# Two-phase attention fusion of image tokens and text with class masking

A Trainium2 kernel in raw Bass, and a series of changes to it. Each change is traced through the code, then its result is given.

`first_phase` embeds the image tokens on the tensor engine and then pipelines 16 pairs of batch elements through normalisation, attention, a residual sum, a second normalisation and query and key projections, which go to DRAM as fp16 high and low parts. `class_phase` turns the stored similarity parts into thresholded class rows, and `second_phase` pipelines 32 batch elements through an attention that takes those rows as extra contraction rows. Each engine has its own instruction stream, and `run_steps` emits its stages at fixed lags, with a static prologue and epilogue around an unrolled `Fori`. The sync engine moves data by DMA, the tensor engine writes PSUM, the scalar and vector engines evacuate and normalise it, and the Pool engine clears buffers and computes reciprocal roots. Counted semaphores order the hand-overs between engines within a phase, and some within one engine.

## The inputs

The reference program's inputs, by name, type and shape:

~~~text
x: float32 [32, 96, 96, 3]
txt: float32 [32, 128, 256]
L0_tok_W: float32 [256, 768]
L0_tok_b: float32 [256]
L0_attn_W_Q: float32 [256, 256]
L0_attn_W_K: float32 [256, 256]
L0_attn_W_V: float32 [256, 256]
L0_ffn_g_info: float32 [12, 2, 256]
L0_ffn_W_qkv: float32 [256, 768]
L0_ffn_W_proj: float32 [256, 256]
L0_ffn_b_proj: float32 [256]
~~~

## The kernel

This version passes the check below. Parts that the changes do not touch are left out, as marked.

~~~python
from contextlib import ExitStack
import concourse.bass as bass
from concourse import mybir
F32 = mybir.dt.float32
F16 = mybir.dt.float16
ALU = mybir.AluOpType
ACT = mybir.ActivationFunctionType
AX_X = mybir.AxisListType.X
B, D = 32, 256
NTOK, NTXT = 36, 128
T = NTOK + NTXT
PATCH = 768
H, DH, REG = 16, 16, 5
P = 128
TAIL = T - P
GAP = 64
PT = GAP + TAIL
NPAIR = B // 2
TQ = T + REG
QTAIL = TQ - P
KC = D // P
NE = B * NTOK // P
KE = PATCH // P
EPS = 1e-5
MASKED = -1e30
QUARTER = T // 4
CLASS = 60000.0
KPAD = 192
SHIFT_ROW = 127
C_ID, C_M0, C_MT, C_BB, C_OB = 0, 128, 256, 420, 548
C_REGBIG, C_NREG, C_REG, C_HALF = 612, 653, 694, 735
C_END = 737
def need(eng, sem, count):
    if not isinstance(count, int) or count > 0:
        eng.wait_ge(sem, count)
def upto(count, most):
    return min(count, most) if isinstance(count, int) else count
def run_steps(eng, stages, first, loop_from, loop_to, last, unroll):
    def one(step, t, u):
        for lag, total, emit in stages:
            if t is None:
                n = step - lag
                if 0 <= n < total:
                    emit(n, n % unroll, n // unroll)
            else:
                emit(t * unroll + (u - lag), (u - lag) % unroll, t + (u - lag) // unroll)
    for step in range(first, loop_from):
        one(step, None, 0)
    with eng.Fori(loop_from // unroll, loop_to // unroll) as t:
        for u in range(unroll):
            one(None, t, u)
    for step in range(loop_to, last):
        one(step, None, 0)
def fusion_program(nc, xt, txt, w_tok, b_tok, a_wqt, a_wkt, a_wv, f_wqkv, f_wqt, f_g, f_wp, f_bp, consts, consts16, out):
    scratch = {
        "h_tok": nc.dram_tensor("h_tok", (B * NTOK, D), F32).ap(),
        "q": nc.dram_tensor("q_split", (H, 2, DH, B, TQ), F16).ap(),
        "k": nc.dram_tensor("k_split", (H, 2, DH, B, T), F16).ap(),
        "sim": nc.dram_tensor("sim_parts", (2, H, B * T), F32).ap(),
        "cls": nc.dram_tensor("class_rows", (4, B * T), F16).ap(),
    }
    with ExitStack() as whole:
        def sb(name, shape, dt=F32, ctx=whole):
            return ctx.enter_context(nc.sbuf_tensor(name, shape, dt))
# ... lines 65 to 77 left out
def first_phase(nc, keep, scratch, xt, txt, w_tok, b_tok, a_wqt, a_wkt, a_wv, f_wqkv, f_wqt, f_g, f_wp, f_bp, consts):
    con, ident16, ident, h0, ht, x2t, wv2, wp, bp = keep
    with ExitStack() as ctx:
        def sb(name, shape, dt=F32):
            return ctx.enter_context(nc.sbuf_tensor(name, shape, dt))
        def sem(name):
            return ctx.enter_context(nc.semaphore(name))
# ... lines 85 to 114 left out
        ptt = sb("ptt", [P, PT])
        qh, ql = ([sb(f"{n}{j}", [P, KC, 2, TQ], F16) for j in range(2)] for n in ("qh", "ql"))
        kh, kl = ([sb(f"{n}{j}", [P, KC, 2 * T], F16) for j in range(2)] for n in ("kh", "kl"))
        qsq = sb("qsq", [P, KC, 2 * T])
        ss = [sb(f"ss{j}", [64, 2 * T]) for j in range(2)]
        def ps(name, shape):
            return ctx.enter_context(nc.psum_tensor(name, shape, F32))
# ... lines 122 to 125 left out
        pR = ps("pR", [P, 512])
        ld_w0, ld_w1, ld_w2 = sem("ld_w0"), sem("ld_w1"), sem("ld_w2")
        ld_xi = [sem(f"ld_xi{j}") for j in range(3)]
        ld_h = [sem(f"ld_h{j}") for j in range(2)]
        names = ("cleared e_done e_evac wqk_done wqk_ready gsq_ready gss_done gss_ready grn_ready gn_ready gblk_ready "
                 "wg_done wg_ready id16_ready st1_done mv1_done ve1_done rs1_done x1_ready t1_done x1t_ready qt_done qt_ready "
                 "v_done v_ready s_done sm_done nm_ready p_ready sum_added rsum_ready pt_done pts_ready pv_done h1_done "
                 "st2_done mv2_done ve2_done rs2_done x2_ready t2_done x2t_ready q_done q_hi q_lo q_dup k_done k_hi k_lo "
                 "sim_done sim_evac dve_turn pool_turn sp_turn").split()
        s = {n: sem(n) for n in names}
        st_he = [sem(f"st_he{j}") for j in range(3)]
# ... lines 137 to 139 left out
        NS = 20
        LOOP = (6, 16)
        with nc.Block() as block:
            @block.sync
            def _(sp):
                sp.dma_start(wt[:, :, :], w_tok).then_inc(ld_w0, 16)
                sp.dma_start(bt[:, :], b_tok.broadcast_to([P, D])).then_inc(ld_w0, 16)
                sp.dma_start(con[:, :], consts).then_inc(ld_w0, 16)
                for j in range(3):
                    sp.dma_start(xi[j][:, :, :], xt[:, j, :, :]).then_inc(ld_xi[j], 16)
# ... lines 150 to 164 left out
                for j in range(3):
                    sp.wait_ge(st_he[j], 16 * NE // 3)
                sp.wait_ge(s["cleared"], 1)
                def load_h(n, k, half):
                    need(sp, s["st1_done"], (n - 1) * 3)
                    for b in range(2):
                        tok = scratch["h_tok"][bass.ds(n * 2 * NTOK + b * NTOK, NTOK), :]
                        sp.dma_start(h0[0:NTOK, bass.ds(n * 2 + b, 1), :], tok).then_inc(ld_h[k], 16)
                        sp.dma_start(h0[NTOK:P, bass.ds(n * 2 + b, 1), :],
                                     txt[bass.ds(n * 2 + b, 1), 0:P - NTOK, :].rearrange("b t d -> t b d")).then_inc(ld_h[k], 16)
                        sp.dma_start(ht[GAP * b:GAP * b + TAIL, bass.ds(n, 1), :],
                                     txt[bass.ds(n * 2 + b, 1), P - NTOK:NTXT, :].rearrange("b t d -> t b d")).then_inc(ld_h[k], 16)
                def store_q(n, k, half):
                    sp.wait_ge(s["q_dup"], 2 * n + 2)
                    for i, src in enumerate((qh, ql)):
                        for c in range(KC):
                            dst = scratch["q"][c * 8:c * 8 + 8, i, :, :, :].rearrange("h d b t -> h d (b t)")
                            sp.dma_start(dst[:, :, bass.ds(n * 2 * TQ, 2 * TQ)],
                                         src[k][:, c, :, :].rearrange("p b t -> p (b t)")).then_inc(st_q[k], 16)
                def store_k(n, k, half):
                    sp.wait_ge(s["k_lo"], n + 1)
                    for i, src in enumerate((kh, kl)):
                        for c in range(KC):
                            dst = scratch["k"][c * 8:c * 8 + 8, i, :, :, :].rearrange("h d b t -> h d (b t)")
                            sp.dma_start(dst[:, :, bass.ds(n * 2 * T, 2 * T)], src[k][:, c, :]).then_inc(st_k[k], 16)
                def store_sim(n, k, half):
                    sp.wait_ge(s["sim_evac"], n + 1)
                    sp.sem_inc(s["sp_turn"], 1)
                    for i in range(2):
                        sp.dma_start(scratch["sim"][i, :, bass.ds(n * 2 * T, 2 * T)],
                                     ss[k][32 * (1 - i):32 * (1 - i) + H, :]).then_inc(st_s[k], 16)
                run_steps(sp, [(-1, NPAIR, load_h), (4, NPAIR, store_q), (4, NPAIR, store_k), (4, NPAIR, store_sim)],
                          -1, 6, 14, NS, 2)
                for j in range(2):
                    sp.wait_ge(st_q[j], 64 * NPAIR // 2)
                    sp.wait_ge(st_k[j], 64 * NPAIR // 2)
                    sp.wait_ge(st_s[j], 32 * NPAIR // 2)
            @block.gpsimd
            def _(pool):
                for i, (t, value) in enumerate(((ht[32:64, :, :], 0.0), (p2[:, P:P + PT], 0.0), (mx[96:P, :], 0.0),
                                                (mv1[96:P, :, :], 0.0), (mv2[96:P, :, :], 0.0), (su[:, :], 1.0),
                                                (mhalf[:, :], -0.5), (wg[:, :, :], 0.0))):
                    pool.memset(t, value).then_inc(s["cleared"], 1)
                    pool.wait_ge(s["cleared"], i + 1)
                pool.wait_ge(s["gss_ready"], 1)
                pool.tensor_tensor(grn[:, :], gss[:, :], mhalf[:, 0:KC], ALU.pow).then_inc(s["grn_ready"], 1)
                pool.wait_ge(s["grn_ready"], 1)
                def rstd(mv, ve, rs, i):
                    def emit(n, k, half):
                        pool.wait_ge(s[f"mv{i}_done"], (n + 1) * 3)
                        pool.sem_inc(s["pool_turn"], 1)
                        pool.tensor_scalar(ve[:, :], mv[:, :, 1], EPS, 1.0, ALU.add, ALU.mult).then_inc(s[f"ve{i}_done"], 1)
                        pool.wait_ge(s[f"ve{i}_done"], n + 1)
                        pool.tensor_tensor(rs[:, :], ve[:, :], mhalf[:, :], ALU.pow).then_inc(s[f"rs{i}_done"], 1)
                        pool.wait_ge(s[f"rs{i}_done"], n + 1)
                    return emit
                def register_copies(n, k, half):
                    pool.wait_ge(s["q_lo"], n + 1)
                    pool.sem_inc(s["pool_turn"], 1)
                    for i, t in enumerate((qh[k], ql[k])):
                        t3 = t[:, :, :, :].rearrange("p c b t -> p (c b) t")
                        pool.tensor_copy(t3[:, :, T:TQ], t3[:, :, 0:REG]).then_inc(s["q_dup"], 1)
                        pool.wait_ge(s["q_dup"], 2 * n + i + 1)
                        pool.sem_inc(s["pool_turn"], 1)
                run_steps(pool, [(4, NPAIR, register_copies), (0, NPAIR, rstd(mv1, ve1, rs1, 1)), (3, NPAIR, rstd(mv2, ve2, rs2, 2))],
                          0, 6, 16, NS, 2)
            @block.tensor
            def _(pe):
                pe.wait_ge(ld_w0, 48)
                for n in range(NE):
                    pe.wait_ge(ld_xi[n % 3], 16 * (n // 3 + 1))
                    if n >= 2:
                        pe.wait_ge(s["e_evac"], n - 1)
                    for c in range(KE):
                        mm = pe.matmul(pP[:, n % 2, 0:D], xi[n % 3][:, c, :], wt[:, c, :], start=(c == 0), stop=(c == KE - 1))
                    mm.then_inc(s["e_done"], 1)
                pe.wait_ge(ld_w1, 48)
                for i in range(KC):
                    for c in range(KC):
                        mm = pe.matmul(pV[:, 0, i * D:(i + 1) * D], wqt[:, c, i * P:(i + 1) * P], wkt[:, c, :],
                                       start=(c == 0), stop=(c == KC - 1))
                mm.then_inc(s["wqk_done"], 1)
# ... lines 247 to 257 left out
                def transpose_in(x, done):
                    for c in range(KC):
                        for j in range(3):
                            w = PT if j == 2 else P
                            mm = pe.transpose(pT[:, c, j * P:j * P + w], x[0:w, j, c * P:(c + 1) * P], ident[0:w, 0:w])
                    mm.then_inc(s[done], 1)
# ... lines 264 to 279 left out
                def rows_by(lhs, rhs, done):
# ... lines 281 to 283 left out
                    for b in range(2):
                        w = GAP if b == 0 else TAIL
                        for c in range(KC):
                            mm = pe.matmul(pV[GAP * b:GAP * b + w, 1, 0:D], lhs(b, c, P, w), rhs(c), start=(c == 0), stop=(c == KC - 1))
                    mm.then_inc(s[done], 1)
                def vproj(n, k, half):
# ... lines 290 to 292 left out
                def scores(n, k, half):
# ... lines 294 to 300 left out
                    for b in range(2):
                        w = GAP if b == 0 else TAIL
                        for c in range(KC):
                            mm = pe.matmul(pS[GAP * b:GAP * b + w, 2 * P:2 * P + T], qt[:, c, b * T + P:b * T + P + w],
                                           flat[:, c, b * T:b * T + T], start=(c == 0), stop=(c == KC - 1))
                    mm.then_inc(s["s_done"], 1)
                def ptrans(n, k, half):
# ... lines 308 to 311 left out
                    pe.transpose(pR[:, 2 * P:2 * P + PT], p2[0:PT, 0:P], ident[0:PT, 0:PT])
                    pe.transpose(pR[0:PT, 2 * P + PT:2 * P + 2 * PT], p2[0:PT, P:P + PT], ident[0:PT, 0:PT]).then_inc(s["pt_done"], 1)
                def context(n, k, half):
                    pe.wait_ge(s["pts_ready"], (n + 1) * 2)
# ... lines 316 to 350 left out
            def _(act):
                act.wait_ge(s["wqk_done"], 1)
                nc.scalar.activation(wqk[:, :, :].rearrange("p c d -> p (c d)"), pV[:, 0, :], ACT.Copy, scale=1.0 / 16.0).then_inc(s["wqk_ready"], 1)
                def exps(n, k, half):
                    act.wait_ge(s["nm_ready"], n + 1)
                    need(act, s["pt_done"], n)
                    for b in range(2):
                        nc.scalar.activation(p0[:, b, :], sm[:, b * P:(b + 1) * P], ACT.Exp, bias=nm[:, b:b + 1],
                                             accum_out=su[:, b:b + 1]).then_inc(s["p_ready"], 1)
                    nc.scalar.activation(p2[0:PT, 0:P], sm[0:PT, 2 * P:3 * P], ACT.Exp, bias=nm[0:PT, 2:3],
                                         accum_out=su[0:PT, 2:3]).then_inc(s["p_ready"], 1)
                    for b in range(2):
                        r = slice(GAP * b, GAP * b + (GAP if b == 0 else TAIL))
                        nc.scalar.activation(p2[r, P + GAP * b:P + GAP * b + TAIL], sm[r, 3 * P:2 * P + T], ACT.Exp, bias=nm[r, 2:3],
                                             accum_out=su[r, 3:4]).then_inc(s["p_ready"], 1)
                def qt_copy(n, k, half):
                    act.wait_ge(s["qt_done"], n + 1)
                    need(act, s["s_done"], n)
                    nc.scalar.activation(qt[:, :, :], pP[:, :, 0:2 * T], ACT.Copy).then_inc(s["qt_ready"], 1)
                def v_copy(n, k, half):
                    act.wait_ge(s["v_done"], n + 1)
                    nc.scalar.activation(v0[k][:, :, :].rearrange("p b d -> p (b d)"), pV[:, 0, :], ACT.Copy).then_inc(s["v_ready"], 1)
                    nc.scalar.activation(vt[k][0:PT, :], pV[0:PT, 1, 0:D], ACT.Copy).then_inc(s["v_ready"], 1)
                def x1t_copy(n, k, half):
                    act.wait_ge(s["t1_done"], n + 1)
# ... lines 376 to 378 left out
                    nc.scalar.activation(x1t[k][:, :, :, P:T],
                                         pT[:, :, 2 * P:3 * P].rearrange("p c (b t) -> p c b t", b=2)[:, :, :, 0:TAIL],
                                         ACT.Copy).then_inc(s["x1t_ready"], 1)
                def q_high(n, k, half):
# ... lines 383 to 386 left out
                    nc.scalar.activation(qsq[:, :, :], pP[:, :, 0:2 * T], ACT.Square).then_inc(s["q_hi"], 1)
                    nc.scalar.activation(qh[k][:, :, :, 0:T], q4, ACT.Copy, scale=0.25).then_inc(s["q_hi"], 1)
                def k_high(n, k, half):
                    act.wait_ge(s["k_done"], n + 1)
# ... lines 391 to 399 left out
            def _(dve):
                dve.wait_ge(ld_w0, 48)
                dve.tensor_copy(ident16[:, :], ident).then_inc(s["id16_ready"], 1)
                for n in range(NE):
# ... lines 404 to 408 left out
                dve.tensor_tensor(gsq[:, :], gcol[:, :], gcol[:, :], ALU.mult).then_inc(s["gsq_ready"], 1)
                dve.wait_ge(s["gss_done"], 1)
                dve.tensor_copy(gss[:, :], pR[:, 0:KC]).then_inc(s["gss_ready"], 1)
                dve.wait_ge(s["grn_ready"], 1)
                dve.tensor_tensor(gn[:, :], gcol[:, :], grn[:, :], ALU.mult).then_inc(s["gn_ready"], 1)
                dve.wait_ge(s["gn_ready"], 1)
                for c in range(KC):
                    dve.tensor_scalar(gblk[:, c, :], con[:, C_OB + 32 * c:C_OB + 32 * c + H], gn[:, c:c + 1], None,
                                      ALU.mult).then_inc(s["gblk_ready"], 1)
                dve.wait_ge(s["wg_done"], 1)
                dve.wait_ge(s["cleared"], 8)
                dve.tensor_copy(wg[:, :, 0:H], pS[:, 0:KC * H].rearrange("p (c h) -> p c h", c=KC)).then_inc(s["wg_ready"], 1)
                def rows(n, j):
                    return h0[:, bass.ds(n * 2 + j, 1), :].rearrange("p a d -> p (a d)") if j < 2 else \
                        ht[0:PT, bass.ds(n, 1), :].rearrange("p a d -> p (a d)")
                def width(j):
                    return PT if j == 2 else P
                def stats(n, st, mv, i):
                    dve.sem_inc(s["dve_turn"], 1)
                    for j in range(3):
                        dve.bn_stats(st[0:width(j), j, :], rows(n, j)).then_inc(s[f"st{i}_done"], 1)
                    dve.wait_ge(s[f"st{i}_done"], 3 * n + 3)
                    dve.sem_inc(s["dve_turn"], 1)
                    for j in range(3):
                        dve.bn_aggr(mv[0:width(j), j, :], st[0:width(j), j, :]).then_inc(s[f"mv{i}_done"], 1)
                def normalise(n, x, mv, rs, ready):
                    for j in range(3):
                        w = width(j)
                        dve.tensor_scalar(x[0:w, j, :], rows(n, j), mv[0:w, j, 0:1], rs[0:w, j:j + 1],
                                          ALU.subtract, ALU.mult).then_inc(s[ready], 1)
                def stats1(n, k, half):
                    dve.wait_ge(ld_h[k], half * 96 + 96)
                    stats(n, st1, mv1, 1)
                def norm1(n, k, half):
                    dve.wait_ge(s["rs1_done"], n + 1)
                    need(dve, s["t1_done"], n)
                    normalise(n, x1, mv1, rs1, "x1_ready")
                def masks(n, k, half):
                    dve.wait_ge(s["s_done"], n + 1)
                    need(dve, s["p_ready"], 5 * n)
                    dve.sem_inc(s["dve_turn"], 1)
                    for j, (c0, w, c) in enumerate(((0, P, C_M0), (P, P, C_M0), (2 * P, T, C_MT))):
                        r = width(j)
                        dve.tensor_tensor_reduce(sm[0:r, c0:c0 + w], pS[0:r, c0:c0 + w], con[0:r, c:c + w], 1.0, -3e38,
                                                 ALU.add, ALU.max, mx[0:r, j:j + 1]).then_inc(s["sm_done"], 1)
                    dve.wait_ge(s["sm_done"], 3 * n + 3)
                    dve.tensor_scalar(nm[:, :], mx[:, :], -1.0, None, ALU.mult).then_inc(s["nm_ready"], 1)
                def sums(n, k, half):
                    dve.wait_ge(s["p_ready"], 5 * n + 5)
                    dve.tensor_tensor(su[0:PT, 2:3], su[0:PT, 2:3], su[0:PT, 3:4], ALU.add).then_inc(s["sum_added"], 1)
                    dve.wait_ge(s["sum_added"], n + 1)
                    dve.reciprocal(rsum[:, :], su[:, 0:3]).then_inc(s["rsum_ready"], 1)
                def pts_copy(n, k, half):
                    dve.wait_ge(s["pt_done"], n + 1)
                    need(dve, s["pv_done"], n)
                    dve.tensor_copy(pts[:, :], pR[:, 0:2 * P + PT]).then_inc(s["pts_ready"], 1)
                    dve.tensor_copy(ptt[0:PT, :], pR[0:PT, 2 * P + PT:2 * P + 2 * PT]).then_inc(s["pts_ready"], 1)
                def h1_stats2(n, k, half):
                    dve.wait_ge(s["pv_done"], n + 1)
                    dve.wait_ge(s["rsum_ready"], n + 1)
                    for j in range(3):
                        r = width(j)
                        src = pV[:, 0, j * D:(j + 1) * D] if j < 2 else pV[0:PT, 1, 0:D]
                        dve.scalar_tensor_tensor(out=rows(n, j), in0=src, scalar=rsum[0:r, j:j + 1], in1=rows(n, j),
                                                 op0=ALU.mult, op1=ALU.add).then_inc(s["h1_done"], 1)
                    dve.wait_ge(s["h1_done"], 3 * n + 3)
                    stats(n, st2, mv2, 2)
                def norm2(n, k, half):
                    dve.wait_ge(s["rs2_done"], n + 1)
                    need(dve, s["t2_done"], n)
                    normalise(n, x2, mv2, rs2, "x2_ready")
                def x2t_copy(n, k, half):
                    dve.wait_ge(s["t2_done"], n + 1)
                    pair = x2t[:, :, bass.ds(n * 2 * T, 2 * T)].rearrange("p c (b t) -> p c b t", b=2)
                    dve.tensor_copy(pair[:, :, :, 0:P], pT[:, :, 0:2 * P].rearrange("p c (b t) -> p c b t", b=2)).then_inc(s["x2t_ready"], 1)
                    dve.tensor_copy(pair[:, :, :, P:T],
                                    pT[:, :, 2 * P:3 * P].rearrange("p c (b t) -> p c b t", b=2)[:, :, :, 0:TAIL]).then_inc(s["x2t_ready"], 1)
                def q_low(n, k, half):
                    dve.wait_ge(s["q_hi"], 2 * n + 2)
                    q4 = pP[:, :, 0:2 * T].rearrange("p c (b t) -> p c b t", b=2)
                    dve.scalar_tensor_tensor(out=ql[k][:, :, :, 0:T], in0=q4, scalar=0.25, in1=qh[k][:, :, :, 0:T],
                                             op0=ALU.mult, op1=ALU.subtract).then_inc(s["q_lo"], 1)
                def k_low(n, k, half):
# ... lines 492 to 496 left out
def class_phase(nc, keep, scratch):
    con, ident16, ident = keep[:3]
    with ExitStack() as ctx:
        def sb(name, shape, dt=F32):
            return ctx.enter_context(nc.sbuf_tensor(name, shape, dt))
        def sem(name):
            return ctx.enter_context(nc.semaphore(name))
# ... lines 504 to 521 left out
        ps = ctx.enter_context(nc.psum_tensor("ps_class", [P, 512], F32))
        pb = ctx.enter_context(nc.psum_tensor("ps_range", [P, 512], F32))
# ... lines 524 to 527 left out
            def _(sp):
                for i, dst in enumerate((sq, num)):
                    sp.dma_start(dst[:, :, :], scratch["sim"][i, :, :].rearrange("h (p t) -> p h t", t=QUARTER)).then_inc(ld, 16)
                sp.wait_ge(dve_step, 19)
                sp.dma_start(scratch["cls"].rearrange("r (p t) -> p r t", t=QUARTER), cls[:, :, :]).then_inc(st, 16)
                sp.wait_ge(st, 16)
            @block.scalar
            def _(act):
                act.wait_ge(ld, 32)
                nc.scalar.activation(nrm[:, :], sq[:, :, :].rearrange("p h t -> p (h t)"), ACT.Sqrt).then_inc(nrm_ready, 1)
            @block.tensor
            def _(pe):
                pe.wait_ge(dve_step, 8)
                pe.transpose(ps[0:2, 0:P], ext[:, :], ident).then_inc(ext_t, 1)
                pe.wait_ge(dve_step, 10)
                pe.matmul(pb[:, 0:2], ones2[:, :], gd[:, :], start=True, stop=True).then_inc(ext_b, 1)
            @block.vector
            def _(dve):
                chain = [0]
                def step(ins):
                    ins.then_inc(dve_step, 1)
                    chain[0] += 1
                    dve.wait_ge(dve_step, chain[0])
                step(dve.memset(ones2[:, :], 1.0))
                dve.wait_ge(nrm_ready, 1)
                step(dve.reciprocal(rec[:, :], nrm[:, :]))
                step(dve.scalar_tensor_tensor(out=cos[:, :, :].rearrange("p h t -> p (h t)"), in0=num[:, :, :].rearrange("p h t -> p (h t)"),
                                              scalar=1.0 / H, in1=rec[:, :], op0=ALU.mult, op1=ALU.mult))
                step(dve.tensor_reduce(sim[:, :], cos[:, :, :].rearrange("p h t -> p t h"), AX_X, ALU.add))
                step(dve.tensor_scalar(nsim[:, :], sim[:, :], -1.0, None, ALU.mult))
                big = con[:, C_REGBIG:C_REGBIG + QUARTER]
                step(dve.tensor_tensor_reduce(junk[:, 0, :], nsim[:, :], big, 1.0, -3e38, ALU.subtract, ALU.max, ext[:, 0:1]))
                step(dve.tensor_tensor_reduce(junk[:, 1, :], sim[:, :], big, 1.0, -3e38, ALU.subtract, ALU.max, ext[:, 1:2]))
                step(dve.memset(cls[:, :, :], 0.0))
                dve.wait_ge(ext_t, 1)
                step(dve.tensor_reduce(g2[:, :], ps[0:2, 0:P], AX_X, ALU.max))
                step(dve.tensor_scalar(gd[:, :], ident[0:2, 0:2], g2[:, 0:1], None, ALU.mult))
                dve.wait_ge(ext_b, 1)
                step(dve.tensor_copy(rng[:, :], pb[:, 0:2]))
                step(dve.tensor_tensor(dd[:, 0:1], rng[:, 0:1], rng[:, 1:2], ALU.add))
                step(dve.tensor_scalar(dd[:, 1:2], dd[:, 0:1], 0.9, None, ALU.mult))
                step(dve.tensor_scalar(pos[:, :], sim[:, :], rng[:, 0:1], dd[:, 1:2], ALU.add, ALU.is_gt))
                nreg = con[:, C_NREG:C_NREG + QUARTER]
                reg = con[:, C_REG:C_REG + QUARTER]
                step(dve.tensor_tensor(ca[:, :], pos[:, :], nreg, ALU.mult))
                dve.scalar_tensor_tensor(out=cn[:, :], in0=ca[:, :], scalar=-1.0, in1=nreg, op0=ALU.mult, op1=ALU.add).then_inc(dve_step, 1)
                chain[0] += 1
                dve.wait_ge(dve_step, chain[0])
                step(dve.tensor_scalar(cls[:, 3, :], ca[:, :], -CLASS, None, ALU.mult))
                step(dve.tensor_tensor(ca[:, :], ca[:, :], reg, ALU.add))
                dve.tensor_scalar(cls[:, 0, :], ca[:, :], CLASS, None, ALU.mult)
                dve.tensor_scalar(cls[:, 1, :], cn[:, :], CLASS, None, ALU.mult)
                dve.tensor_scalar(cls[:, 2, :], cn[:, :], -CLASS, None, ALU.mult).then_inc(dve_step, 1)
def second_phase(nc, keep, scratch, consts16, out):
    con, ident16, ident, h0, ht, x2t, wv2, wp, bp = keep
    with ExitStack() as ctx:
        def sb(name, shape, dt=F32):
            return ctx.enter_context(nc.sbuf_tensor(name, shape, dt))
        def sem(name):
            return ctx.enter_context(nc.semaphore(name))
        def ps(name, shape):
            return ctx.enter_context(nc.psum_tensor(name, shape, F32))
        QW = H * TQ + 32
        qs = [sb(f"qs{j}", [P, QW], F16) for j in range(4)]
        ks = [sb(f"ks{j}", [P, H, KPAD], F16) for j in range(4)]
        mx = [sb(f"mx{j}", [P, 24]) for j in range(2)]
        mh = [sb(f"mh{j}", [P, 24], F16) for j in range(2)]
        mr = [sb(f"mr{j}", [16, P], F16) for j in range(2)]
# ... lines 596 to 598 left out
        xc = [sb(f"xc{j}", [P, KC, 2 * T]) for j in range(2)]
        vm = [sb(f"vm{j}", [P, H, 32]) for j in range(4)]
        vt = [sb(f"vt2_{j}", [P, H, 32]) for j in range(4)]
        os_ = sb("os", [P, 4, TQ])
        rd = sb("rd", [P, 2, H])
        on = sb("on", [P, 2, D])
        OFW = KC * TQ + 24
        of = [sb(f"of{j}", [P, OFW]) for j in range(2)]
        hb = sb("hb", [P, 3, D])
        ot = [sb(f"ot{j}", [P, 3, D]) for j in range(2)]
# ... lines 609 to 612 left out
        pM16 = pX[:, 1, :].bitcast(F16)
        names = ("set_up a_done a_max mh_ready mt_done mt_evac b_done e_ready pv_done os_ready c1_done rd_ready on_ready "
                 "c2_done of_copied of_ready v_done v_ready f_done hb_ready out_ready").split()
        s = {n: sem(n) for n in names}
        ld_set = sem("ld_set")
        ld_stack = [sem(f"ld_stack{j}") for j in range(4)]
        ld_shift = [sem(f"ld_shift{j}") for j in range(4)]
        ld_xc = [sem(f"ld_xc{j}") for j in range(2)]
        st_out = [sem(f"st_out{j}") for j in range(2)]
        def q_head(j, rows, h, c0, w):
            return qs[j][0:rows, h * TQ + c0:h * TQ + c0 + w]
        GROUPS = [(False, 0), (True, 0), (False, 1), (False, 2), (True, 1), (False, 3)]
        SETUP = 4 * 5 + 2
        LOOP = (8, 32)
        NSTEP = 36
        def tiles(group):
            tail, g = group
            if not tail:
                return [(4 * g + i, 0, i) for i in range(4)]
            return [(8 * g + 2 * i + j, GAP * j, i) for i in range(4) for j in range(2)]
        def pair_of(n, half, k):
            return half * 2 + k // 2
        with nc.Block() as block:
            @block.gpsimd
            def _(pool):
                blank = []
                for j in range(4):
                    blank += [(qs[j][64:P, :], 0.0), (qs[j][0:64, H * TQ:QW], 0.0), (ks[j][:, :, :], 0.0),
                              (vm[j][:, :, 16:32], 1.0), (vt[j][:, :, :], 0.0)]
                blank += [(of[j][:, KC * TQ:OFW], 0.0) for j in range(2)]
                for j in range(4):
                    v4 = vt[j][:, :, :].rearrange("p (g e) c -> p g e c", e=2)
                    blank += [(v4[GAP * e:GAP * e + TAIL, :, e, 16:17], 1.0) for e in range(2)]
                for i, (t, value) in enumerate(blank):
                    pool.memset(t, value).then_inc(s["set_up"], 1)
                    pool.wait_ge(s["set_up"], i + 1)
                def biased(n, k, half):
                    if k % 2 == 0:
                        return
                    p = pair_of(n, half, k)
                    need(pool, s["out_ready"], 3 * p)
                    pool.tensor_tensor(hb[:, 0:2, :], h0[:, bass.ds(p * 2, 2), :], bp[:, :].rearrange("p (a d) -> p a d", a=1).broadcast_to([P, 2, D]),
                                       ALU.add).then_inc(s["hb_ready"], 1)
                    pool.wait_ge(s["hb_ready"], 2 * p + 1)
                    pool.tensor_tensor(hb[0:PT, 2, :], ht[0:PT, bass.ds(p, 1), :].rearrange("p a d -> p (a d)"), bp[0:PT, :],
                                       ALU.add).then_inc(s["hb_ready"], 1)
                run_steps(pool, [(2, B, biased)], 2, *LOOP, NSTEP, 4)
            @block.sync
            def _(sp):
                sp.wait_ge(s["set_up"], SETUP + 8)
                for j in range(4):
                    q3 = qs[j][:, 0:H * TQ].rearrange("p (h t) -> p h t", h=H)
                    sp.dma_start(q3[65:66, :, T:TQ], consts16[0:1, 0:H * REG].rearrange("o (h t) -> o h t", h=H)).then_inc(ld_set, 16)
                    sp.dma_start(ks[j][SHIFT_ROW:P, :, 0:T], consts16[1:2, 0:H * T].rearrange("o (h t) -> o h t", h=H)).then_inc(ld_set, 16)
                def load_stack(n, k, half):
                    need(sp, s["b_done"], 6 * (n - 3))
                    q3 = qs[k][:, 0:H * TQ].rearrange("p (h t) -> p h t", h=H)
                    for r in range(2):
                        sp.dma_start(q3[32 * r:32 * r + 32, :, :],
                                     scratch["q"][:, :, :, bass.ds(n, 1), :].rearrange("h k d b t -> (k d) h (b t)")).then_inc(ld_stack[k], 16)
                    sp.dma_start(ks[k][0:32, :, 0:T],
                                 scratch["k"][:, :, :, bass.ds(n, 1), :].rearrange("h k d b t -> (k d) h (b t)")).then_inc(ld_stack[k], 16)
                    for r, i in ((32, 1), (48, 0)):
                        sp.dma_start(ks[k][r:r + 16, :, 0:T],
                                     scratch["k"][:, i, :, bass.ds(n, 1), :].rearrange("h d b t -> d h (b t)")).then_inc(ld_stack[k], 16)
                    for i, dst in enumerate((q3[64:66, :, 0:T], ks[k][64:66, :, 0:T])):
                        row = scratch["cls"][2 * i:2 * i + 2, bass.ds(n * T, T)].rearrange("r (a t) -> r a t", a=1)
                        sp.dma_start(dst, row.broadcast_to([2, H, T])).then_inc(ld_stack[k], 16)
                def load_xc(n, k, half):
                    if k % 2 == 1:
                        return
                    p = pair_of(n, half, k)
                    need(sp, s["v_done"], p - 1)
                    sp.dma_start(xc[k // 2][:, :, :], x2t[:, :, bass.ds(p * 2 * T, 2 * T)]).then_inc(ld_xc[k // 2], 16)
                def load_shift(n, k, half):
                    sp.wait_ge(s["mt_evac"], 2 * n + 2)
                    q3 = qs[k][:, 0:H * TQ].rearrange("p (h t) -> p h t", h=H)
                    q4 = qs[k][:, 0:H * TQ].rearrange("p (g e t) -> p g e t", e=2, t=TQ)
                    sp.dma_start(q3[SHIFT_ROW:P, :, 0:P], mr[k % 2][:, :]).then_inc(ld_shift[k], 16)
                    for e in range(2):
                        sp.dma_start(q4[SHIFT_ROW:P, :, e, P:TQ], mrt[k % 2][:, GAP * e:GAP * e + QTAIL]).then_inc(ld_shift[k], 16)
                def store_out(n, k, half):
                    if k % 2 == 0:
                        return
                    p = pair_of(n, half, k)
                    pp = k // 2
                    sp.wait_ge(s["out_ready"], 3 * p + 3)
                    sp.dma_start(out[bass.ds(p * 2, 2), 0:P, :].rearrange("b t d -> t b d"), ot[pp][:, 0:2, :]).then_inc(st_out[pp], 16)
                    for b in range(2):
                        sp.dma_start(out[bass.ds(p * 2 + b, 1), P:T, :].rearrange("b t d -> t (b d)"),
                                     ot[pp][GAP * b:GAP * b + TAIL, 2, :]).then_inc(st_out[pp], 16)
                run_steps(sp, [(1, B, load_shift), (-2, B, load_stack), (-1, B, load_xc), (2, B, store_out)], -2, 4, 28, NSTEP, 4)
                for j in range(2):
                    sp.wait_ge(st_out[j], 48 * NPAIR // 2)
            @block.tensor
            def _(pe):
                pe.wait_ge(ld_set, 128)
                pe.wait_ge(s["set_up"], SETUP + 8)
                def logits(pD, group, n, k, rows, shifted):
                    for h, at, slot in tiles(group):
                        bank, col = slot // 2, slot % 2
                        if shifted:
                            lhs = ks[k][:, h, P:KPAD] if group[0] else ks[k][:, h, 0:P]
                            rhs = q_head(k, P, h, 0, TQ)
                        else:
                            lhs = q_head(k, rows, h, P, GAP) if group[0] else q_head(k, rows, h, 0, P)
                            rhs = ks[k][0:rows, h, 0:T]
                        w = TQ if shifted else T
                        m = GAP if group[0] else P
                        mm = pe.matmul(pD[at:at + m, bank, col * w:(col + 1) * w], lhs, rhs, start=True, stop=True)
                    return mm
                def a_group(i):
                    def emit(n, k, half):
                        if i == 0:
                            pe.wait_ge(ld_stack[k], half * 112 + 112)
                        need(pe, s["a_max"], 6 * n + i)
                        logits(pA, GROUPS[i], n, k, SHIFT_ROW, False).then_inc(s["a_done"], 1)
                    return emit
                def b_group(i):
                    def emit(n, k, half):
                        if i == 0:
                            pe.wait_ge(ld_shift[k], half * 48 + 48)
                        need(pe, s["e_ready"], 6 * n + i)
                        logits(pB, GROUPS[i], n, k, P, True).then_inc(s["b_done"], 1)
                    return emit
                def pv_group(a):
                    def emit(n, k, half):
                        if a == 0:
                            p = pair_of(n, half, k)
                            pe.wait_ge(s["v_ready"], 6 * p + 6)
                            need(pe, s["os_ready"], n)
                        pe.wait_ge(s["e_ready"], 6 * n + (2, 3, 5, 6)[a])
                        for q in range(4):
                            h = 4 * a + q
                            dst = pO[32 * q:32 * q + 32, a // 2, (a % 2) * TQ:(a % 2 + 1) * TQ]
                            pe.matmul(dst, vm[k][:, h, :], em[:, h, :], start=True, stop=False, skip_group_check=True)
                        for q in range(4):
                            h = 4 * a + q
                            dst = pO[32 * q:32 * q + 32, a // 2, (a % 2) * TQ:(a % 2 + 1) * TQ]
                            mm = pe.matmul(dst, vt[k][:, h, :], et[:, h // 2, :], start=False, stop=True, skip_group_check=True)
                        mm.then_inc(s["pv_done"], 1)
# ... lines 754 to 805 left out
            def _(act):
                act.wait_ge(s["set_up"], SETUP + 8)
                def mt_copy(n, k, half):
                    act.wait_ge(s["mt_done"], n + 1)
                    if not isinstance(n, int) or n >= 2:
                        act.wait_ge(ld_shift[(k - 2) % 4], 48 * (half + 1 if k >= 2 else half))
                    nc.scalar.activation(mr[k % 2][:, :], pM16[0:16, 0:P], ACT.Copy).then_inc(s["mt_evac"], 1)
                    nc.scalar.activation(mrt[k % 2][:, :], pM16[0:8, P:2 * P], ACT.Copy).then_inc(s["mt_evac"], 1)
                def os_copy(n, k, half):
                    act.wait_ge(s["pv_done"], 4 * n + 4)
                    need(act, s["c1_done"], n)
                    nc.scalar.activation(os_[:, :, :].rearrange("p (i a) t -> p i (a t)", i=2), pO[:, :, 0:2 * TQ], ACT.Copy).then_inc(s["os_ready"], 1)
                def of_copy(n, k, half):
                    act.wait_ge(s["c2_done"], n + 1)
                    nc.scalar.activation(of[k % 2][:, 0:KC * TQ], pX[:, 0, 0:KC * TQ], ACT.Copy).then_inc(s["of_copied"], 1)
                def v_copy(n, k, half):
                    if k % 2 == 1:
                        return
                    p = pair_of(n, half, k)
                    act.wait_ge(s["v_done"], p + 1)
                    need(act, s["pv_done"], 4 * (n - 2))
                    for b in range(2):
                        nc.scalar.activation(vm[k + b][:, :, 0:16], pX[:, 0, b * D:(b + 1) * D].rearrange("p (h d) -> p h d", h=H),
                                             ACT.Copy).then_inc(s["v_ready"], 1)
                    for b in range(2):
                        src = pX[GAP * b:GAP * b + TAIL, 1, 0:D].rearrange("p (g e d) -> p g e d", e=2, d=DH)
                        dst = vt[k + b][:, :, 0:16].rearrange("p (g e) d -> p g e d", e=2)
                        for e in range(2):
                            nc.scalar.activation(dst[GAP * e:GAP * e + TAIL, :, e, :], src[:, :, e, :], ACT.Copy).then_inc(s["v_ready"], 1)
                def e_group(i):
                    tail, g = GROUPS[i]
                    def emit(n, k, half):
                        act.wait_ge(s["b_done"], 6 * n + i + 1)
                        need(act, s["pv_done"], 4 * (n - 1) + (2 * g + 2 if tail else g + 1))
                        dst = (et if tail else em)[:, 4 * g:4 * g + 4, :].rearrange("p (i a) t -> p i (a t)", i=2)
                        nc.scalar.activation(dst, pB[:, :, 0:2 * TQ], ACT.Exp).then_inc(s["e_ready"], 1)
                    return emit
                run_steps(act, [(1, B, mt_copy), (2, B, os_copy), (2, B, of_copy), (0, B, v_copy)] +
                          [(1, B, e_group(i)) for i in range(6)], 0, *LOOP, NSTEP, 4)
            @block.vector
            def _(dve):
                dve.wait_ge(s["set_up"], SETUP + 8)
                def a_max(i):
                    tail, g = GROUPS[i]
                    def emit(n, k, half):
                        dve.wait_ge(s["a_done"], 6 * n + i + 1)
                        c0 = 16 + 4 * g if tail else 4 * g
                        dve.tensor_reduce(mx[k % 2][:, c0:c0 + 4].rearrange("p (i a) -> p i a", i=2),
                                          pA[:, :, 0:2 * T].rearrange("p i (a t) -> p i a t", t=T), AX_X, ALU.max).then_inc(s["a_max"], 1)
                    return emit
                def negate(n, k, half):
                    dve.wait_ge(s["a_max"], 6 * n + 6)
                    need(dve, s["mt_done"], n - 1)
                    dve.tensor_scalar(mh[k % 2][:, :], mx[k % 2][:, :], -1.0, -CLASS, ALU.mult, ALU.max).then_inc(s["mh_ready"], 1)
                def norm(n, k, half):
                    dve.wait_ge(s["c1_done"], n + 1)
# ... lines 862 to 876 left out
                def residual(n, k, half):
# ... lines 878 to 880 left out
                    dve.wait_ge(s["f_done"], p + 1)
                    dve.wait_ge(s["hb_ready"], 2 * p + 2)
                    need(dve, st_out[pp], 48 * half)
                    for j in range(3):
# ... lines 885 to 909 left out
def kernel(**inputs):
# ... lines 911 to 937 left out
    args = [nc.dram_tensor(m, v.shape, mybir.dt.from_np(v.dtype), kind="ExternalInput").ap() for m, v in arrays.items()]
    out = nc.dram_tensor("out", (B, T, D), F32, kind="ExternalOutput").ap()
# ... lines 940 to 943 left out
~~~

## The check

Each version is built for the chip and then run in the instruction-level simulator with its race detector on. The run must end, and the outputs must be finite and agree with the reference within bounds. A version can fail by a data race (a PSUM bank conflict among them), a semaphore race, a deadlock, NaN or inf, wrong values, a read of memory that it has not written, or a refusal by the build. The simulator fills memory that was never written with NaN and refuses most reads of bytes that still belong to an earlier tile.

## Change 1, to the kernel above

~~~diff
--- before.py
+++ after.py
@@ -189,7 +189,6 @@
                             sp.dma_start(dst[:, :, bass.ds(n * 2 * T, 2 * T)], src[k][:, c, :]).then_inc(st_k[k], 16)
                 def store_sim(n, k, half):
                     sp.wait_ge(s["sim_evac"], n + 1)
-                    sp.sem_inc(s["sp_turn"], 1)
                     for i in range(2):
                         sp.dma_start(scratch["sim"][i, :, bass.ds(n * 2 * T, 2 * T)],
                                      ss[k][32 * (1 - i):32 * (1 - i) + H, :]).then_inc(st_s[k], 16)
@@ -216,16 +215,13 @@
                         pool.tensor_scalar(ve[:, :], mv[:, :, 1], EPS, 1.0, ALU.add, ALU.mult).then_inc(s[f"ve{i}_done"], 1)
                         pool.wait_ge(s[f"ve{i}_done"], n + 1)
                         pool.tensor_tensor(rs[:, :], ve[:, :], mhalf[:, :], ALU.pow).then_inc(s[f"rs{i}_done"], 1)
-                        pool.wait_ge(s[f"rs{i}_done"], n + 1)
                     return emit
                 def register_copies(n, k, half):
                     pool.wait_ge(s["q_lo"], n + 1)
-                    pool.sem_inc(s["pool_turn"], 1)
-                    for i, t in enumerate((qh[k], ql[k])):
+                    pool.wait_ge(s["cleared"], 8)
+                    for t in (qh[k], ql[k]):
                         t3 = t[:, :, :, :].rearrange("p c b t -> p (c b) t")
                         pool.tensor_copy(t3[:, :, T:TQ], t3[:, :, 0:REG]).then_inc(s["q_dup"], 1)
-                        pool.wait_ge(s["q_dup"], 2 * n + i + 1)
-                        pool.sem_inc(s["pool_turn"], 1)
                 run_steps(pool, [(4, NPAIR, register_copies), (0, NPAIR, rstd(mv1, ve1, rs1, 1)), (3, NPAIR, rstd(mv2, ve2, rs2, 2))],
                           0, 6, 16, NS, 2)
             @block.tensor
~~~

The change deletes the `sp_turn` increment in `store_sim`, the closing `rs` wait in `rstd`, and the `pool_turn` increments and `q_dup` waits in `register_copies`, which now waits on `cleared`. Two things are to be checked: whether each rewrite of `ve1` or `ve2` comes after the preceding `pow` has read it, and whether `q_dup` at `2 * n + 2` proves both copies landed before `store_q` reads `qh` and `ql`.

`rstd` writes `ve` with `tensor_scalar`, waits on its `ve` semaphore at `n + 1`, then issues the `pow` that reads it. Both instructions cover 128 partitions from partition 0, so a given Q7 core serves the same sixteen partitions in each. The Trainium skill's page "GPSIMD Engine Reference" says that a core starts the next instruction once it finishes its share of the one before. On the vector engine `norm1` and `norm2` wait for `rs1_done` and `rs2_done` at `n + 1` before the next pair's `bn_aggr`, and Pool waits for that `bn_aggr`'s count before the next trip's `tensor_scalar`, which therefore rewrites `ve` only after the `pow` has read it, without the deleted wait. `ve1` and `ve2` are separate buffers.

Each trip of `register_copies` issues two copies, on `qh[k]` and `ql[k]`, also on 128 partitions from 0, and each adds 1 to `q_dup`, so pair `n` ends at `2 * n + 2`. A completion needs all eight cores, and each core runs in order, so no later copy counts before these two. `store_q` reads landed columns. The added wait on `cleared` at 8 was already met during set-up, and `store_sim` still waits for `sim_evac` at `n + 1`.

Verdict: it passes the check.

Result: the version passed the check.

## Change 2, on top of change 1

~~~diff
--- before.py
+++ after.py
@@ -189,6 +189,7 @@
                             sp.dma_start(dst[:, :, bass.ds(n * 2 * T, 2 * T)], src[k][:, c, :]).then_inc(st_k[k], 16)
                 def store_sim(n, k, half):
                     sp.wait_ge(s["sim_evac"], n + 1)
+                    sp.sem_inc(s["sp_turn"], 1)
                     for i in range(2):
                         sp.dma_start(scratch["sim"][i, :, bass.ds(n * 2 * T, 2 * T)],
                                      ss[k][32 * (1 - i):32 * (1 - i) + H, :]).then_inc(st_s[k], 16)
@@ -200,14 +201,16 @@
                     sp.wait_ge(st_s[j], 32 * NPAIR // 2)
             @block.gpsimd
             def _(pool):
-                for i, (t, value) in enumerate(((ht[32:64, :, :], 0.0), (p2[:, P:P + PT], 0.0), (mx[96:P, :], 0.0),
-                                                (mv1[96:P, :, :], 0.0), (mv2[96:P, :, :], 0.0), (su[:, :], 1.0),
-                                                (mhalf[:, :], -0.5), (wg[:, :, :], 0.0))):
-                    pool.memset(t, value).then_inc(s["cleared"], 1)
-                    pool.wait_ge(s["cleared"], i + 1)
+                pool.memset(ht[32:64, :, :], 0.0).then_inc(s["cleared"], 1)
+                pool.memset(p2[:, P:P + PT], 0.0).then_inc(s["cleared"], 1)
+                for t in (mx[96:P, :], mv1[96:P, :, :], mv2[96:P, :, :]):
+                    pool.memset(t, 0.0).then_inc(s["cleared"], 1)
+                pool.memset(su[:, :], 1.0).then_inc(s["cleared"], 1)
+                pool.memset(mhalf[:, :], -0.5).then_inc(s["cleared"], 1)
+                pool.memset(wg[:, :, :], 0.0).then_inc(s["cleared"], 1)
+                pool.wait_ge(s["cleared"], 8)
                 pool.wait_ge(s["gss_ready"], 1)
                 pool.tensor_tensor(grn[:, :], gss[:, :], mhalf[:, 0:KC], ALU.pow).then_inc(s["grn_ready"], 1)
-                pool.wait_ge(s["grn_ready"], 1)
                 def rstd(mv, ve, rs, i):
                     def emit(n, k, half):
                         pool.wait_ge(s[f"mv{i}_done"], (n + 1) * 3)
@@ -218,7 +221,7 @@
                     return emit
                 def register_copies(n, k, half):
                     pool.wait_ge(s["q_lo"], n + 1)
-                    pool.wait_ge(s["cleared"], 8)
+                    pool.sem_inc(s["pool_turn"], 1)
                     for t in (qh[k], ql[k]):
                         t3 = t[:, :, :, :].rearrange("p c b t -> p (c b) t")
                         pool.tensor_copy(t3[:, :, T:TQ], t3[:, :, 0:REG]).then_inc(s["q_dup"], 1)
@@ -631,17 +634,19 @@
         with nc.Block() as block:
             @block.gpsimd
             def _(pool):
-                blank = []
                 for j in range(4):
-                    blank += [(qs[j][64:P, :], 0.0), (qs[j][0:64, H * TQ:QW], 0.0), (ks[j][:, :, :], 0.0),
-                              (vm[j][:, :, 16:32], 1.0), (vt[j][:, :, :], 0.0)]
-                blank += [(of[j][:, KC * TQ:OFW], 0.0) for j in range(2)]
+                    pool.memset(qs[j][64:P, :], 0.0).then_inc(s["set_up"], 1)
+                    pool.memset(qs[j][0:64, H * TQ:QW], 0.0).then_inc(s["set_up"], 1)
+                    pool.memset(ks[j][:, :, :], 0.0).then_inc(s["set_up"], 1)
+                    pool.memset(vm[j][:, :, 16:32], 1.0).then_inc(s["set_up"], 1)
+                    pool.memset(vt[j][:, :, :], 0.0).then_inc(s["set_up"], 1)
+                for j in range(2):
+                    pool.memset(of[j][:, KC * TQ:OFW], 0.0).then_inc(s["set_up"], 1)
+                pool.wait_ge(s["set_up"], SETUP)
                 for j in range(4):
                     v4 = vt[j][:, :, :].rearrange("p (g e) c -> p g e c", e=2)
-                    blank += [(v4[GAP * e:GAP * e + TAIL, :, e, 16:17], 1.0) for e in range(2)]
-                for i, (t, value) in enumerate(blank):
-                    pool.memset(t, value).then_inc(s["set_up"], 1)
-                    pool.wait_ge(s["set_up"], i + 1)
+                    for e in range(2):
+                        pool.memset(v4[GAP * e:GAP * e + TAIL, :, e, 16:17], 1.0).then_inc(s["set_up"], 1)
                 def biased(n, k, half):
                     if k % 2 == 0:
                         return
@@ -649,7 +654,6 @@
                     need(pool, s["out_ready"], 3 * p)
                     pool.tensor_tensor(hb[:, 0:2, :], h0[:, bass.ds(p * 2, 2), :], bp[:, :].rearrange("p (a d) -> p a d", a=1).broadcast_to([P, 2, D]),
                                        ALU.add).then_inc(s["hb_ready"], 1)
-                    pool.wait_ge(s["hb_ready"], 2 * p + 1)
                     pool.tensor_tensor(hb[0:PT, 2, :], ht[0:PT, bass.ds(p, 1), :].rearrange("p a d -> p (a d)"), bp[0:PT, :],
                                        ALU.add).then_inc(s["hb_ready"], 1)
                 run_steps(pool, [(2, B, biased)], 2, *LOOP, NSTEP, 4)
~~~

The change issues the set-up memsets of both phases without a wait after each, drops the `grn_ready` and `hb_ready` waits on the pool engine, and puts two `sem_inc` calls back, one of them in place of a `cleared` wait. Two things are to be checked: whether `cleared` at 1 proves the `ht[32:64]` memset finished before `load_h` writes `ht`, and whether every `vt` zero memset finishes before the memsets of ones.

`load_h` writes `ht` rows 0 to 35 and 64 to 99 behind `sp.wait_ge(s["cleared"], 1)`. The `ht[32:64, :, :]` memset is the first of the eight, and every later memset also needs cores 0 and 1, which run their shares in order, so the first count is its own. In the second phase 4 × 5 + 2 = 22 memsets precede the wait at `SETUP`, which is 22, so every `vt` zero lands before a one.

The memsets among themselves remain. Channels go to the Q7 cores in sixteens from an instruction's first partition. For `ht[32:64, :, :]` core 0 writes partitions 32 to 47; for `p2[:, P:P + PT]` core 2 writes them, and core 2 had no share of the first memset. The Trainium skill's page "GPSIMD Engine Reference" says consecutive Pool instructions are no barrier between cores, and no wait stands here.

Two cores can thus write the same sixteen partitions unordered, a race although the bytes differ. `qs[j][64:P, :]` and `ks[j][:, :, :]` clash likewise, in the later phase.

Verdict: it fails with a data race.

Result: the version failed with a data race.

~~~text
RaceCondition: Serialization hazard (Pool instruction with Q7 core 0 writing SBUF partitions 32-47 then Pool instruction with Q7 core 2 writing SBUF partitions 32-47): the earlier instruction is Pool instruction #5 and engine Pool is only synchronized with Pool instructions through #4 when the current instruction issues; two Q7 cores both reading, or both writing, the same 16 SBUF partitions at the same time can corrupt data and hang the Pool engine (seen on trn2 hardware). Make the Pool engine wait for the earlier instruction's completion before it issues the current one.
Earlier instruction:
I-550 :  PL Memset out=[dt.float32@ht_set+131072:[[4096, 32], [1, 4096]]] mode=Const constant=0  update:S[cleared]++1
Current instruction:
I-551 :  PL Memset out=[dt.float32@p2_set+128:[[228, 128], [1, 100]]] mode=Const constant=0  update:S[cleared]++1
~~~

## Change 3, to the kernel above

~~~diff
--- before.py
+++ after.py
@@ -208,15 +208,13 @@
                     pool.wait_ge(s["cleared"], i + 1)
                 pool.wait_ge(s["gss_ready"], 1)
                 pool.tensor_tensor(grn[:, :], gss[:, :], mhalf[:, 0:KC], ALU.pow).then_inc(s["grn_ready"], 1)
-                pool.wait_ge(s["grn_ready"], 1)
                 def rstd(mv, ve, rs, i):
                     def emit(n, k, half):
                         pool.wait_ge(s[f"mv{i}_done"], (n + 1) * 3)
-                        pool.sem_inc(s["pool_turn"], 1)
+                        pool.wait_ge(s["cleared"], 8)
                         pool.tensor_scalar(ve[:, :], mv[:, :, 1], EPS, 1.0, ALU.add, ALU.mult).then_inc(s[f"ve{i}_done"], 1)
                         pool.wait_ge(s[f"ve{i}_done"], n + 1)
                         pool.tensor_tensor(rs[:, :], ve[:, :], mhalf[:, :], ALU.pow).then_inc(s[f"rs{i}_done"], 1)
-                        pool.wait_ge(s[f"rs{i}_done"], n + 1)
                     return emit
                 def register_copies(n, k, half):
                     pool.wait_ge(s["q_lo"], n + 1)
@@ -225,7 +223,6 @@
                         t3 = t[:, :, :, :].rearrange("p c b t -> p (c b) t")
                         pool.tensor_copy(t3[:, :, T:TQ], t3[:, :, 0:REG]).then_inc(s["q_dup"], 1)
                         pool.wait_ge(s["q_dup"], 2 * n + i + 1)
-                        pool.sem_inc(s["pool_turn"], 1)
                 run_steps(pool, [(4, NPAIR, register_copies), (0, NPAIR, rstd(mv1, ve1, rs1, 1)), (3, NPAIR, rstd(mv2, ve2, rs2, 2))],
                           0, 6, 16, NS, 2)
             @block.tensor
~~~

The change removes the pool engine's `grn_ready` wait, the closing `rs` wait in `rstd` and a `pool_turn` increment in `register_copies`, and waits on `cleared` where `rstd` incremented `pool_turn`. Two things are to be checked: whether `rstd` reads `mv1` and `mv2` only after their `bn_aggr` writes, and whether `ve1`, `ve2`, `rs1` and `rs2` are rewritten only after their previous readers have finished.

`stats` issues three `bn_aggr` per pair, each adding 1 to `mv1_done` or `mv2_done`, and `rstd` waits for `(n + 1) * 3`. The vector queue is strict FIFO, so that count includes the pair's third. In the tail column `bn_aggr` leaves rows 100 to 127 alone; the memsets from row 96 fill them, and Pool has passed `cleared` at 8 by then, so the added wait is met at once.

`ve` is read by `pow`. Both it and `tensor_scalar` cover 128 partitions from 0; `norm1` and `norm2` wait for `rs1_done` and `rs2_done` at `n + 1` before the next pair's `bn_aggr`, and Pool waits for that `bn_aggr`'s count, `(n + 2) * 3`, before the next `tensor_scalar`, so the next rewrite follows the read.

`rs` is read by `normalise`. The next `pow` sits behind `(n + 2) * 3`, hence behind the next pair's `bn_aggr`. That rewrites the one `mv` buffer which `normalise` also reads, so the kernel's in-order vector queue has to hold `normalise` first. The deleted `rs` wait made Pool wait for its own `pow` and never covered that reader. The `pow` on `grn` also starts at partition 0, and its reader on the vector engine keeps its own `grn_ready` wait.

Verdict: it passes the check.

Result: the version passed the check.

## Change 4, to the kernel above

~~~diff
--- before.py
+++ after.py
@@ -208,7 +208,6 @@
                     pool.wait_ge(s["cleared"], i + 1)
                 pool.wait_ge(s["gss_ready"], 1)
                 pool.tensor_tensor(grn[:, :], gss[:, :], mhalf[:, 0:KC], ALU.pow).then_inc(s["grn_ready"], 1)
-                pool.wait_ge(s["grn_ready"], 1)
                 def rstd(mv, ve, rs, i):
                     def emit(n, k, half):
                         pool.wait_ge(s[f"mv{i}_done"], (n + 1) * 3)
@@ -225,7 +224,6 @@
                         t3 = t[:, :, :, :].rearrange("p c b t -> p (c b) t")
                         pool.tensor_copy(t3[:, :, T:TQ], t3[:, :, 0:REG]).then_inc(s["q_dup"], 1)
                         pool.wait_ge(s["q_dup"], 2 * n + i + 1)
-                        pool.sem_inc(s["pool_turn"], 1)
                 run_steps(pool, [(4, NPAIR, register_copies), (0, NPAIR, rstd(mv1, ve1, rs1, 1)), (3, NPAIR, rstd(mv2, ve2, rs2, 2))],
                           0, 6, 16, NS, 2)
             @block.tensor
@@ -635,17 +633,19 @@
         with nc.Block() as block:
             @block.gpsimd
             def _(pool):
-                blank = []
                 for j in range(4):
-                    blank += [(qs[j][64:P, :], 0.0), (qs[j][0:64, H * TQ:QW], 0.0), (ks[j][:, :, :], 0.0),
-                              (vm[j][:, :, 16:32], 1.0), (vt[j][:, :, :], 0.0)]
-                blank += [(of[j][:, KC * TQ:OFW], 0.0) for j in range(2)]
+                    pool.memset(qs[j][64:P, :], 0.0).then_inc(s["set_up"], 1)
+                    pool.memset(qs[j][0:64, H * TQ:QW], 0.0).then_inc(s["set_up"], 1)
+                    pool.memset(ks[j][:, :, :], 0.0).then_inc(s["set_up"], 1)
+                    pool.memset(vm[j][:, :, 16:32], 1.0).then_inc(s["set_up"], 1)
+                    pool.memset(vt[j][:, :, :], 0.0).then_inc(s["set_up"], 1)
+                for j in range(2):
+                    pool.memset(of[j][:, KC * TQ:OFW], 0.0).then_inc(s["set_up"], 1)
+                pool.wait_ge(s["set_up"], SETUP)
                 for j in range(4):
                     v4 = vt[j][:, :, :].rearrange("p (g e) c -> p g e c", e=2)
-                    blank += [(v4[GAP * e:GAP * e + TAIL, :, e, 16:17], 1.0) for e in range(2)]
-                for i, (t, value) in enumerate(blank):
-                    pool.memset(t, value).then_inc(s["set_up"], 1)
-                    pool.wait_ge(s["set_up"], i + 1)
+                    for e in range(2):
+                        pool.memset(v4[GAP * e:GAP * e + TAIL, :, e, 16:17], 1.0).then_inc(s["set_up"], 1)
                 def biased(n, k, half):
                     if k % 2 == 0:
                         return
@@ -653,7 +653,6 @@
                     need(pool, s["out_ready"], 3 * p)
                     pool.tensor_tensor(hb[:, 0:2, :], h0[:, bass.ds(p * 2, 2), :], bp[:, :].rearrange("p (a d) -> p a d", a=1).broadcast_to([P, 2, D]),
                                        ALU.add).then_inc(s["hb_ready"], 1)
-                    pool.wait_ge(s["hb_ready"], 2 * p + 1)
                     pool.tensor_tensor(hb[0:PT, 2, :], ht[0:PT, bass.ds(p, 1), :].rearrange("p a d -> p (a d)"), bp[0:PT, :],
                                        ALU.add).then_inc(s["hb_ready"], 1)
                 run_steps(pool, [(2, B, biased)], 2, *LOOP, NSTEP, 4)
~~~

The change drops the pool engine's `grn_ready` wait, a `pool_turn` increment and the `hb_ready` wait in `biased`, and replaces the second phase's wait per memset with one wait at `SETUP`. Two things are to be checked: whether `set_up` at `SETUP` proves every `vt` zero memset finished before the ones are written, and whether `hb_ready` at `2 * p + 2` proves both `hb` writes landed before `residual` reads them.

The memsets before the wait number 4 × 5 + 2 = 22, and `SETUP` is the same sum, so `pool.wait_ge(s["set_up"], SETUP)` passes only when all have completed, the four on `vt` included. The ones in `vt` follow it. `biased` adds 1 to `hb_ready` twice per pair; both additions start at partition 0 and each core runs in order, so `2 * p + 2` proves both landed.

Among the 22 no wait is left. Channels go to the Q7 cores in sixteens from the start partition, so for `qs[j][64:P, :]` core 0 writes partitions 64 to 79, 2736 elements in each. `qs[j][0:64, H * TQ:QW]` uses cores 0 to 3 as well. `ks[j][:, :, :]` gives 64 to 79 to core 4, which had no share in either. By the Trainium skill's page "GPSIMD Engine Reference" queue order does not hold core 4 back.

At `j` = 0 two cores thus write the same sixteen partitions unordered, a race although the buffers differ. The last memset of ones, on partitions 64 to 99, also lacks a wait before the first `hb` addition, later in the queue.

Verdict: it fails with a data race.

Result: the version failed with a data race.

~~~text
RaceCondition: Serialization hazard (Pool instruction with Q7 core 0 writing SBUF partitions 64-79 then Pool instruction with Q7 core 4 writing SBUF partitions 64-79): the earlier instruction is Pool instruction #111 and engine Pool is only synchronized with Pool instructions through #110 when the current instruction issues; two Q7 cores both reading, or both writing, the same 16 SBUF partitions at the same time can corrupt data and hang the Pool engine (seen on trn2 hardware). Make the Pool engine wait for the earlier instruction's completion before it issues the current one.
Earlier instruction:
I-2504 :  PL Memset out=[dt.float16@qs0_set+175104:[[2736, 64], [1, 2736]]] mode=Const constant=0  update:S[set_up]++1
Current instruction:
[cut]
~~~
